# A change to a kernel

A Trainium2 kernel in Tile for eight cores. Each change is traced through the code before it is run; then its result is given, and at the end why.

## The inputs

From the reference program:

~~~python
kernel_name = 'mk_xattn_ffn_d2_seqx_r4_0dec0f'
~~~

The reference program's inputs, by name, type and shape, before any split over the cores:

~~~text
x: bfloat16 [4, 512, 512]
ctx_1024: bfloat16 [4, 512, 256]
L0_xattn_Wq: bfloat16 [128, 256]
L0_xattn_bq: bfloat16 [128]
L0_xattn_Wk: bfloat16 [128, 256]
L0_xattn_bk: bfloat16 [128]
L0_ffn_router_w: bfloat16 [512, 16]
L0_ffn_gate_w: bfloat16 [16, 512, 192]
L0_ffn_up_w: bfloat16 [16, 512, 192]
L0_ffn_down_w: bfloat16 [16, 192, 512]
L1_xattn_in_proj_w: bfloat16 [512, 256]
L1_xattn_conv_w: bfloat16 [512, 1, 4]
L1_xattn_conv_b: bfloat16 [512]
L1_xattn_x_proj_w: bfloat16 [48, 512]
L1_xattn_dt_proj_w: bfloat16 [512, 16]
L1_xattn_dt_proj_b: bfloat16 [512]
L1_xattn_A_log: bfloat16 [512, 16]
L1_xattn_D: bfloat16 [512]
L1_ffn_gate_w: bfloat16 [8, 512]
L1_ffn_w1: bfloat16 [8, 512, 2048]
L1_ffn_b1: bfloat16 [8, 2048]
L1_ffn_w2: bfloat16 [8, 2048, 512]
L1_ffn_b2: bfloat16 [8, 512]
~~~

## The kernel

This version passes the check below.

~~~python
import concourse.bass as bass
from concourse import mybir
from concourse.bass import RemoteDMATransfer
from concourse.libnrt import (
    PhysicalAddress,
    get_dma_mask_from_physical,
    logical_to_physical_core_id,
)
from concourse.masks import make_identity
FP32 = mybir.dt.float32
BF16 = mybir.dt.bfloat16
FP16 = mybir.dt.float16
U32 = mybir.dt.uint32
AF = mybir.ActivationFunctionType
ALU = mybir.AluOpType
AX = mybir.AxisListType
ET = mybir.EngineType
GROUP = [list(range(8))]
def input_shard_spec():
    bb = ("core_a", "core_b")
    return {
        "x": (bb, "hbm", None),
        "ctx_1024": (bb, None, None),
        "L1_xattn_dt_proj_w": ("hbm", None),
        "L1_xattn_dt_proj_b": ("hbm",),
        "L1_xattn_A_log": ("hbm", None),
        "L1_xattn_D": ("hbm",),
    }
def _phys(arm, rank):
    lg = arm.logical - arm.logical % 8 + rank
    return logical_to_physical_core_id(lg, arm.node_id_4, trn_type="TRN2")
def _engines(src, dst, taken, count):
    free = get_dma_mask_from_physical(src, dst) & ~taken
    mine = [e for e in range(16) if free >> e & 1][:count]
    assert len(mine) == count, (src, dst, hex(free))
    return sum(1 << e for e in mine)
def kernel(tc, ins, outs):
    nc = tc.nc
    out = outs[0]
    V, S, G, T = nc.vector, nc.scalar, nc.gpsimd, nc.tensor
    pid = nc.sync.partition_id()
    half = pid % 2
    own_row = nc.sync.snap(half * 256)
    oth_row = nc.sync.snap(256 - half * 256)
    from contextlib import ExitStack, nullcontext
    es = ExitStack()
    const = es.enter_context(tc.tile_pool(name="const", bufs=1))
    keep = es.enter_context(tc.tile_pool(name="keep", bufs=1))
    small = es.enter_context(tc.tile_pool(name="small", bufs=2))
    big = ExitStack()
    wpool = big.enter_context(tc.tile_pool(name="wpool", bufs=4))
    spool = big.enter_context(tc.tile_pool(name="spool", bufs=3))
    dpool = big.enter_context(tc.tile_pool(name="dpool", bufs=8))
    front = big.enter_context(tc.tile_pool(name="front", bufs=1))
    ps_mm = es.enter_context(tc.tile_pool(name="ps_mm", bufs=3, space=bass.MemoryType.PSUM))
    ps_tr = es.enter_context(tc.tile_pool(name="ps_tr", bufs=1, space=bass.MemoryType.PSUM))
    ps_acc = es.enter_context(tc.tile_pool(name="ps_acc", bufs=1, space=bass.MemoryType.PSUM))
    Gx = keep.tile([128, 4, 256], BF16, name="Gx")
    parts = keep.tile([1, 8, 8], FP32, name="parts")
    allo = [keep.tile([128, 8, w], BF16, name=f"allo{i}") for i, w in enumerate((512, 256, 256))]
    cc = es.enter_context(tc.collective(replica_groups=GROUP, shared_outs=[Gx[:], parts[:]] + [t[:] for t in allo], sems=5))
    gw, uw, dw = ins["L0_ffn_gate_w"], ins["L0_ffn_up_w"], ins["L0_ffn_down_w"]
    dwf = dw[:, :, :].rearrange("e f d -> (e f) d")
    def load_pair(j):
        gu = wpool.tile([128, 2, 2, 768], BF16, name="gu")
        nc.sync.dma_start(out=gu[:, 0, :, :], in_=gw[2 * j:2 * j + 2, :, :].rearrange("e (p k) f -> p e (k f)", k=4))
        nc.sync.dma_start(out=gu[:, 1, :, :], in_=uw[2 * j:2 * j + 2, :, :].rearrange("e (p k) f -> p e (k f)", k=4))
        dn = wpool.tile([128, 3, 512], BF16, name="dn")
        nc.sync.dma_start(out=dn[:], in_=dwf[384 * j:384 * j + 384, :].rearrange("(c p) d -> p c d", p=128))
        return gu, dn
    def transposes(tag, srcs, ident, dt):
        pool = ps_tr if tag == "trp" else (ps_mm if tag == "mm" else ps_acc)
        rows = srcs[0].shape[0]
        cols = srcs[0].shape[1]
        t = pool.tile([128, 1024 if dt != FP32 else 512], dt, name=tag, tag=tag)
        for i, s in enumerate(srcs):
            T.transpose(t[0:cols, i * rows:(i + 1) * rows], s, ident[0:rows, 0:rows])
        return t[0:cols, 0:len(srcs) * rows]
    front_order = tc.manual_schedule(engines={ET.PE, ET.Activation, ET.DVE, ET.SP})
    front_order.__enter__()
    idf = const.tile([128, 128], FP32, name="idf")
    make_identity(nc, idf[:])
    ctx_sb = front.tile([128, 4, 256], BF16, name="ctx_sb")
    inw = front.tile([128, 4, 256], BF16, name="inw")
    w_in = ins["L1_xattn_in_proj_w"]
    cw = const.tile([128, 4, 4], BF16, name="cw")
    w_cv = ins["L1_xattn_conv_w"]
    prm = front.tile([16, 128], BF16, name="prm")
    xpw = front.tile([48, 2, 256], BF16, name="xpw")
    w_xp = ins["L1_xattn_x_proj_w"]
    w_cb = ins["L1_xattn_conv_b"]
    dtw = const.tile([128, 2, 16], BF16, name="dtw")
    alog = const.tile([128, 2, 16], BF16, name="alog")
    wqk = front.tile([128, 2, 256], BF16, name="wqk")
    xs = front.tile([128, 2, 512], BF16, name="xs")
    rtw = const.tile([128, 4, 16], BF16, name="rtw")
    g8 = const.tile([8, 512], BF16, name="g8")
    b1a = const.tile([128, 128], BF16, name="b1a")
    b2a = const.tile([8, 512], BF16, name="b2a")
    with nc.allow_non_contiguous_dma(reason="small parameter loads"):
        nc.sync.dma_start(out=ctx_sb[:], in_=ins["ctx_1024"][:, :, :].rearrange("o (c p) d -> p (o c) d", p=128))
        nc.scalar.dma_start(out=wqk[:, 0, :], in_=ins["L0_xattn_Wq"][:, :])
        nc.scalar.dma_start(out=wqk[:, 1, :], in_=ins["L0_xattn_Wk"][:, :])
        nc.sync.dma_start(out=inw[:, 0:2, :], in_=w_in[bass.ds(own_row, 256), :].rearrange("(c p) d -> p c d", p=128))
        nc.sync.dma_start(out=inw[:, 2:4, :], in_=w_in[bass.ds(oth_row, 256), :].rearrange("(c p) d -> p c d", p=128))
        nc.scalar.dma_start(out=prm[8:9, :], in_=ins["L0_xattn_bq"][:].rearrange("(o p) -> o p", o=1))
        nc.scalar.dma_start(out=prm[9:10, :], in_=ins["L0_xattn_bk"][:].rearrange("(o p) -> o p", o=1))
        nc.sync.dma_start(out=cw[:, 0:2, :], in_=w_cv[bass.ds(own_row, 256), :, :].rearrange("(c p) o k -> p c (o k)", p=128))
        nc.sync.dma_start(out=cw[:, 2:4, :], in_=w_cv[bass.ds(oth_row, 256), :, :].rearrange("(c p) o k -> p c (o k)", p=128))
        nc.sync.dma_start(out=prm[0:2, :], in_=w_cb[bass.ds(own_row, 256)].rearrange("(c p) -> c p", p=128))
        nc.sync.dma_start(out=prm[2:4, :], in_=w_cb[bass.ds(oth_row, 256)].rearrange("(c p) -> c p", p=128))
        nc.scalar.dma_start(out=prm[4:6, :], in_=ins["L1_xattn_dt_proj_b"][:].rearrange("(c p) -> c p", p=128))
        nc.scalar.dma_start(out=prm[6:8, :], in_=ins["L1_xattn_D"][:].rearrange("(c p) -> c p", p=128))
        nc.sync.dma_start(out=xpw[:, 0, :], in_=w_xp[:, bass.ds(own_row, 256)])
        nc.sync.dma_start(out=xpw[:, 1, :], in_=w_xp[:, bass.ds(oth_row, 256)])
        nc.sync.dma_start(out=xs[:], in_=ins["x"][:, :, :].rearrange("o (m p) d -> p (o m) d", p=128))
        nc.sync.dma_start(out=dtw[:], in_=ins["L1_xattn_dt_proj_w"][:, :].rearrange("(c p) r -> p c r", p=128))
        nc.sync.dma_start(out=alog[:], in_=ins["L1_xattn_A_log"][:, :].rearrange("(c p) n -> p c n", p=128))
        nc.sync.dma_start(out=rtw[:], in_=ins["L0_ffn_router_w"][:, :].rearrange("(p k) e -> p k e", k=4))
    wts = [load_pair(0), load_pair(1)]
    S.preload_act_table_set("silu_and_others")
    warm = front.tile([128, 512], BF16, name="warm", tag="xdh")
    V.memset(warm[:], 0.0)
    idb = const.tile([128, 128], BF16, name="idb")
    V.tensor_copy(idb[:], idf[:])
    idh = const.tile([128, 128], FP16, name="idh")
    V.tensor_copy(idh[:], idf[:])
    xi = front.tile([128, 4, 516], FP16, name="xi")
    V.memset(xi[:, :, 0:4], 0.0)
    mhalf = const.tile([128, 2], FP32, name="mhalf")
    V.memset(mhalf[:], -0.5)
    epst = const.tile([128, 1], FP32, name="epst")
    V.memset(epst[:], 1e-5)
    ones = const.tile([128, 128], FP32, name="ones")
    V.memset(ones[:], 1.0)
    def mm_tile():
        return ps_mm.tile([128, 512], FP32, name="mm", tag="mm")
    def acc_tile(tag):
        return ps_acc.tile([128, 512], FP32, name=tag, tag=tag)
    pw = acc_tile("ya1")
    for i in range(7):
        T.matmul(pw[:], lhsT=warm[:, 0:128], rhs=warm[:], start=True, stop=True)
    def ln_stats(src):
        mv = small.tile([128, 2, 2], FP32, name="mv")
        for m in range(2):
            st = small.tile([128, 6], FP32, name="st")
            V.bn_stats(st[:], src[:, m, :])
            V.bn_aggr(mv[:, m, :], st[:])
        rstd = small.tile([128, 2], FP32, name="rstd")
        V.tensor_scalar(out=rstd[:], in0=mv[:, :, 1], scalar1=1e-5, scalar2=None, op0=ALU.add)
        G.tensor_tensor(out=rstd[:], in0=rstd[:], in1=mhalf[:], op=ALU.pow)
        nm = small.tile([128, 2], FP32, name="nm")
        V.scalar_tensor_tensor(out=nm[:], in0=mv[:, :, 0], scalar=-1.0, in1=rstd[:], op0=ALU.mult, op1=ALU.mult)
        return mv, rstd, nm
    ctxT = front.tile([128, 2, 512], BF16, name="ctxT")
    inT = front.tile([128, 2, 512], BF16, name="inT")
    tp = transposes("trp", [ctx_sb[:, c, k * 128:(k + 1) * 128] for k in range(2) for c in range(4)], idb, BF16)
    V.tensor_copy(ctxT[:].rearrange("p a b -> p (a b)"), tp)
    wqkT = front.tile([128, 2, 2, 128], BF16, name="wqkT")
    tp = transposes("acc1", [wqk[:, j, k * 128:(k + 1) * 128] for j in range(2) for k in range(2)], idb, BF16)
    V.tensor_copy(wqkT[:].rearrange("p a b c -> p (a b c)"), tp)
    tp = transposes("acc0", [inw[:, c, k * 128:(k + 1) * 128] for c in range(2) for k in range(2)], idb, BF16)
    V.tensor_copy(inT[:, :, 0:256].rearrange("p k (c f) -> p c k f", c=2), tp.rearrange("p (c k f) -> p c k f", c=2, k=2))
    tp = transposes("trp", [inw[:, c, k * 128:(k + 1) * 128] for c in range(2, 4) for k in range(2)], idb, BF16)
    V.tensor_copy(inT[:, :, 256:512].rearrange("p k (c f) -> p c k f", c=2), tp.rearrange("p (c k f) -> p c k f", c=2, k=2))
    diag = front.tile([128, 4, 4, 128], FP16, name="diag")
    for c in range(4):
        G.tensor_tensor(out=diag[:, c, :, :], in0=idf[:].rearrange("p (o f) -> p o f", o=1).broadcast_to([128, 4, 128]),
                        in1=cw[:, c, :].rearrange("p (k o) -> p k o", o=1).broadcast_to([128, 4, 128]), op=ALU.mult)
    qk = front.tile([128, 2, 512], FP32, name="qk")
    pq = [acc_tile(f"acc{1 - j}") for j in range(2)]
    for j in range(2):
        for k in range(2):
            T.matmul(pq[j][:], lhsT=wqkT[:, j, k, :], rhs=ctxT[:, k, :], start=(k == 0), stop=(k == 1))
    prmT = const.tile([128, 16], FP32, name="prmT")
    for c in range(4):
        p = mm_tile()
        for k in range(2):
            T.matmul(p[:], lhsT=inT[:, k, c * 128:(c + 1) * 128], rhs=ctxT[:, k, :], start=(k == 0), stop=(k == 1))
        if c % 2 == 0:
            S.copy(xi[:, c, 4:516], p[:])
        else:
            V.tensor_copy(xi[:, c, 4:516], p[:])
        if c == 1:
            tp = transposes("ya0", [prm[0:10, :]], idb, BF16)
            V.tensor_copy(prmT[:, 0:10], tp)
    cb, dtb, Df, bqk = prmT[:, 0:4], prmT[:, 4:6], prmT[:, 6:8], prmT[:, 8:10]
    V.tensor_scalar(out=qk[:, 0, :], in0=pq[0][:], scalar1=bqk[:, 0:1], scalar2=None, op0=ALU.add)
    S.activation(qk[:, 1, :], pq[1][:], AF.Identity, bias=bqk[:, 1:2])
    xpT = const.tile([128, 4, 48], BF16, name="xpT")
    tp = transposes("ya0", [xpw[:, c // 2, (c % 2) * 128:(c % 2 + 1) * 128] for c in range(4)], idb, BF16)
    V.tensor_copy(xpT[:].rearrange("p a b -> p (a b)"), tp)
    dtT = const.tile([16, 256], FP32, name="dtT")
    u = keep.tile([128, 4, 512], FP16, name="u")
    pes, negmax = [None] * 4, [None] * 4
    def energy(mt):
        p = acc_tile(("acc0", "acc1", "ya0", "ya1")[mt])
        T.matmul(p[:], lhsT=qk[:, 0, mt * 128:(mt + 1) * 128], rhs=qk[:, 1, :], start=True, stop=True)
        nmx = small.tile([128, 1], FP32, name=f"nmx{mt}")
        V.tensor_reduce(out=nmx[:], in_=p[:], axis=AX.X, op=ALU.max, negate=True)
        pes[mt], negmax[mt] = p, nmx
    PT = front.tile([128, 4, 512], FP16, name="PT")
    sums, probs = [None] * 4, [None] * 4
    def softmax_exp(mt):
        pe = front.tile([128, 512], FP16, name="pe", bufs=2)
        sm = small.tile([128, 1], FP32, name=f"sm{mt}")
        S.activation(pe[:], pes[mt][:], AF.Exp, bias=negmax[mt][:], accum_out=sm[:])
        sums[mt], probs[mt] = sm, pe
    def softmax_norm(mt):
        rs = small.tile([128, 1], FP32, name="rs")
        V.reciprocal(rs[:], sums[mt][:])
        ph = front.tile([128, 512], FP16, name="ph", bufs=2)
        V.tensor_scalar(out=ph[:], in0=probs[mt][:], scalar1=rs[:], scalar2=None, op0=ALU.mult)
        probs[mt] = ph
    def softmax_transpose(mt):
        t = transposes("trp" if mt % 2 == 0 else "mm", [probs[mt][:, k * 128:(k + 1) * 128] for k in range(4)], idh, FP16)
        src = t.rearrange("p (k j) -> p k j", k=4)
        if mt % 2 == 0:
            V.tensor_copy(PT[:, :, mt * 128:(mt + 1) * 128], src)
        else:
            S.copy(PT[:, :, mt * 128:(mt + 1) * 128], src)
    def warm_pe(n):
        for _ in range(n):
            T.matmul(acc_tile("acc0")[:], lhsT=idb[:], rhs=ctxT[:, 0, :], start=True, stop=True)
    xT = front.tile([128, 4, 256], BF16, name="xT", tag="ctx_sb")
    for c in range(4):
        p = mm_tile()
        for k in range(4):
            T.matmul(p[:], lhsT=diag[:, c, k, :], rhs=xi[:, c, 1 + k:513 + k], start=(k == 0), stop=(k == 3))
        S.activation(u[:, c, :], p[:], AF.Silu, bias=cb[:, c:c + 1])
        if c == 0:
            tp = transposes("trp", [dtw[:, k, :] for k in range(2)], idb, BF16)
            V.tensor_copy(dtT[:], tp)
        if c == 1:
            tp = transposes("trp", [xs[:, m, k * 128:(k + 1) * 128] for k in range(4) for m in range(2)], idb, BF16)
            V.tensor_copy(xT[:].rearrange("p a b -> p (a b)"), tp)
            mv1, rstd1, nm1 = ln_stats(xs)
            x1 = keep.tile([128, 2, 512], FP32, name="x1")
    S.preload_act_table_set("natural_log_exp_and_others")
    energy(0)
    pxd = mm_tile()
    for c in range(4):
        T.matmul(pxd[0:48, :], lhsT=xpT[:, c, :], rhs=u[:, c, :], start=(c == 0), stop=(c == 3))
    energy(1)
    xdf = front.tile([16, 512], FP32, name="xdf")
    S.copy(xdf[:], pxd[0:16, :])
    xdh = front.tile([48, 512], FP16, name="xdh", tag="xdh")
    V.tensor_copy(xdh[:], pxd[0:48, :])
    bc_dram = nc.dram_tensor("bc_scratch", [32, 512], FP16)
    nc.sync.dma_start(out=bc_dram[:, :], in_=xdh[16:48, :])
    BC = keep.tile([128, 2, 16, 512], FP16, name="BC")
    for n0, w in ((0, 2), (2, 2), (4, 4), (8, 4), (12, 4)):
        for j in range(2):
            nc.sync.dma_start(
                out=BC[:, j, n0:n0 + w, :].rearrange("p a b -> p (a b)"),
                in_=bc_dram[j * 16 + n0:j * 16 + n0 + w, :].rearrange("a b -> (a b)").rearrange("(o f) -> o f", o=1).broadcast_to([128, w * 512]),
            )
    wts += [load_pair(2), load_pair(3)]
    nc.sync.dma_start(out=g8[:], in_=ins["L1_ffn_gate_w"][:, :])
    nc.sync.dma_start(out=b1a[:], in_=ins["L1_ffn_b1"][:, :].rearrange("e (c p) -> (e c) p", p=128))
    nc.sync.dma_start(out=b2a[:], in_=ins["L1_ffn_b2"][:, :])
    dt = keep.tile([128, 2, 512], FP32, name="dt")
    du = keep.tile([128, 2, 512], BF16, name="du")
    Aneg = const.tile([128, 2, 16], FP32, name="Aneg")
    S.activation(Aneg[:], alog[:], AF.Exp)
    V.tensor_scalar(out=Aneg[:], in0=Aneg[:], scalar1=-1.0, scalar2=None, op0=ALU.mult)
    softmax_exp(0)
    softmax_exp(1)
    softmax_norm(0)
    softmax_norm(1)
    pd = [mm_tile() for _ in range(2)]
    for c in range(2):
        T.matmul(pd[c][:], lhsT=dtT[:, c * 128:(c + 1) * 128], rhs=xdf[:], start=True, stop=True)
    softmax_transpose(0)
    def softplus(c):
        ex = dpool.tile([128, 512], FP32, name="dA", tag="dA")
        S.activation(ex[:], pd[c][:], AF.Abs, bias=dtb[:, c:c + 1])
        rl = dpool.tile([128, 512], FP32, name="dA", tag="dA")
        S.activation(rl[:], pd[c][:], AF.Relu, bias=dtb[:, c:c + 1])
        S.activation(ex[:], ex[:], AF.Exp, scale=-1.0)
        lg = dpool.tile([128, 512], FP32, name="dA", tag="dA")
        S.activation(lg[:], ex[:], AF.Ln, bias=1.0)
        return ex, rl, lg
    def softplus_fix(c, ex, rl, lg, mid=None):
        t1 = front.tile([128, 512], FP32, name="t1", tag=("xi", "diag")[c])
        E = V if c == 0 else G
        E.tensor_scalar(out=t1[:], in0=ex[:], scalar1=-0.5, scalar2=1.0, op0=ALU.mult, op1=ALU.add)
        E.tensor_tensor(out=t1[:], in0=t1[:], in1=ex[:], op=ALU.mult)
        if mid:
            mid()
        mk = front.tile([128, 512], mybir.dt.uint8, name="mk")
        V.tensor_scalar(out=mk[:], in0=ex[:], scalar1=2.0 ** -9, scalar2=None, op0=ALU.is_lt)
        V.copy_predicated(lg[:], mk[:], t1[:])
        E.tensor_tensor(out=dt[:, c, :], in0=rl[:], in1=lg[:], op=ALU.add)
        E.tensor_tensor(out=du[:, c, :], in0=dt[:, c, :], in1=u[:, c, :], op=ALU.mult)
    sp0 = softplus(0)
    energy(2)
    energy(3)
    softmax_transpose(1)
    softmax_exp(2)
    softmax_exp(3)
    warm_pe(5)
    sp1 = softplus(1)
    def mid():
        softmax_norm(2)
        softmax_norm(3)
        softmax_transpose(2)
        softmax_transpose(3)
    softplus_fix(0, *sp0, mid=mid)
    for m in range(2):
        S.activation(x1[:, m, :], xs[:, m, :], AF.Identity, bias=nm1[:, m:m + 1])
    softplus_fix(1, *sp1)
    mv2 = small.tile([128, 2, 2], FP32, name="mv")
    rstd2 = small.tile([128, 2], FP32, name="rstd")
    nm2 = small.tile([128, 2], FP32, name="nm")
    x2n = front.tile([128, 2, 512], FP16, name="x2n", tag="inw")
    x2T = keep.tile([128, 4, 256], FP16, name="x2T")
    for m in range(2):
        p = mm_tile()
        for k in range(4):
            T.matmul(p[:], lhsT=xT[:, k, m * 128:(m + 1) * 128], rhs=PT[:, k, :], start=(k == 0), stop=(k == 3))
        V.scalar_tensor_tensor(out=x1[:, m, :], in0=p[:], scalar=rstd1[:, m:m + 1], in1=x1[:, m, :], op0=ALU.mult, op1=ALU.add)
        st = small.tile([128, 6], FP32, name="st")
        V.bn_stats(st[:], x1[:, m, :])
        V.bn_aggr(mv2[:, m, :], st[:])
        S.activation(rstd2[:, m:m + 1], mv2[:, m, 1:2], AF.Ln, bias=epst[:])
        S.activation(rstd2[:, m:m + 1], rstd2[:, m:m + 1], AF.Exp, scale=-0.5)
    acc = [acc_tile(f"acc{m}") for m in range(2)]
    for m in range(2):
        T.matmul(acc[m][:], lhsT=idf[:], rhs=x1[:, m, :], start=True, stop=False)
    for m in range(2):
        V.scalar_tensor_tensor(out=nm2[:, m:m + 1], in0=mv2[:, m, 0:1], scalar=-1.0, in1=rstd2[:, m:m + 1], op0=ALU.mult, op1=ALU.mult)
        V.tensor_scalar(out=x2n[:, m, :], in0=x1[:, m, :], scalar1=rstd2[:, m:m + 1], scalar2=nm2[:, m:m + 1], op0=ALU.mult, op1=ALU.add)
        t = transposes("trp" if m == 0 else "mm", [x2n[:, m, :].rearrange("p (q k) -> p k q", k=4)[:, k, :] for k in range(4)], idh, FP16)
        if m == 0:
            S.copy(x2T[:, :, 0:128], t.rearrange("p (k q) -> p k q", k=4))
        else:
            V.tensor_copy(x2T[:, :, 128:256], t.rearrange("p (k q) -> p k q", k=4))
    comb = keep.tile([128, 2, 16], FP32, name="comb")
    plg = mm_tile()
    t8 = small.tile([128, 2, 8], FP32, name="t8")
    nmr = small.tile([128, 2], FP32, name="nmr")
    den = small.tile([128, 2], FP32, name="den")
    es_ = small.tile([128, 2, 16], FP32, name="es_")
    lgr = small.tile([128, 2, 16], FP32, name="lgr")
    for m in range(2):
        for k in range(4):
            T.matmul(plg[:, m * 16:(m + 1) * 16], lhsT=x2T[:, k, m * 128:(m + 1) * 128], rhs=rtw[:, k, :], start=(k == 0), stop=(k == 3))
    V.tensor_copy(lgr[:].rearrange("p m e -> p (m e)"), plg[:, 0:32])
    for m in range(2):
        V.max(t8[:, m, :], lgr[:, m, :])
    V.tensor_scalar(out=nmr[:], in0=t8[:, :, 0], scalar1=-1.0, scalar2=None, op0=ALU.mult)
    for m in range(2):
        S.activation(es_[:, m, :], lgr[:, m, :], AF.Exp, bias=nmr[:, m:m + 1])
    for m in range(2):
        V.scalar_tensor_tensor(out=es_[:, m, :], in0=lgr[:, m, :], scalar=t8[:, m, 1:2], in1=es_[:, m, :], op0=ALU.is_ge, op1=ALU.mult)
    V.tensor_reduce(out=den[:], in_=es_[:], axis=AX.X, op=ALU.add)
    V.reciprocal(den[:], den[:])
    for m in range(2):
        routed = V.tensor_scalar(out=comb[:, m, :], in0=es_[:, m, :], scalar1=den[:, m:m + 1], scalar2=0.5, op0=ALU.mult, op1=ALU.mult)
    front_order.__exit__(None, None, None)
    ya = [ps_acc.tile([128, 512], FP32, name=f"ya{m}", tag=f"ya{m}") for m in range(2)]
    class Pair:
        def __init__(self, j):
            self.j = j
            self.gu, self.dn = wts[j] if j < 4 else load_pair(j)
            self.hh = spool.tile([128, 2, 384], BF16, name="hh", bufs=2)
            self.p = [[None, None], [None, None]]
            self.th, self.uc, self.s1 = [None] * 2, [None] * 2, [None] * 2
        def up(self, m, w):
            p = self.p[m][w] = mm_tile()
            for k in range(4):
                T.matmul(p[:, 0:384], lhsT=x2T[:, k, m * 128:(m + 1) * 128],
                         rhs=self.gu[:, w, :, k * 192:(k + 1) * 192], start=(k == 0), stop=(k == 3))
        def tanh(self, m):
            self.th[m] = spool.tile([128, 384], FP32, name="th", bufs=2)
            tanhs[:] = [S.activation(self.th[m][:], self.p[m][0][:, 0:384], AF.Tanh, scale=0.5)]
        def weigh(self, m):
            self.uc[m] = spool.tile([128, 384], BF16, name="uc", bufs=2)
            for e in range(2):
                S.activation(self.uc[m][:, e * 192:(e + 1) * 192], self.p[m][1][:, e * 192:(e + 1) * 192], AF.Copy,
                             scale=comb[:, m, 2 * self.j + e:2 * self.j + e + 1])
        def gate(self, m):
            self.s1[m] = spool.tile([128, 384], BF16, name="s1", bufs=2)
            V.scalar_tensor_tensor(out=self.s1[m][:], in0=self.th[m][:], scalar=1.0, in1=self.p[m][0][:, 0:384], op0=ALU.add, op1=ALU.mult)
        def product(self, m):
            V.tensor_tensor(out=self.hh[:, m, :], in0=self.s1[m][:], in1=self.uc[m][:], op=ALU.mult)
        def transpose(self):
            self.t = transposes("trp", [self.hh[:, m, c * 128:(c + 1) * 128] for m in range(2) for c in range(3)], idb, BF16)
        def copy(self):
            self.hT = spool.tile([128, 768], BF16, name="hT", bufs=2)
            S.copy(self.hT[:], self.t)
        def down(self):
            for c, m in [(c, m) for c in range(3) for m in range(2)] if self.j < 7 else [(c, m) for m in range(2) for c in range(3)]:
                T.matmul(acc[m][:], lhsT=self.hT[:, (m * 3 + c) * 128:(m * 3 + c + 1) * 128], rhs=self.dn[:, c, :],
                         start=False, stop=(self.j == 7 and c == 2))
    diagD = const.tile([128, 2, 128], FP16, name="diagD")
    for c in range(2):
        V.tensor_scalar(out=diagD[:, c, :], in0=idf[:], scalar1=Df[:, c:c + 1], scalar2=None, op0=ALU.mult)
    exps, tanhs = [], []
    pool_units = {(1, 1), (3, 1), (5, 0), (7, 0), (5, 1), (6, 1)}
    class Unit:
        def __init__(self, q, c):
            self.q, self.c, self.n, self.dA = q, c, 2 * q, [None] * 2
        def inp(self):
            c, n = self.c, self.n
            if n == 0:
                T.matmul(ya[c][:], lhsT=diagD[:, c, :], rhs=u[:, c, :], start=True, stop=False)
            self.db = spool.tile([128, 2, 512], BF16, name="db")
            if (self.q, c) == (0, 0):
                for i in range(2):
                    G.tensor_tensor(out=self.db[:, i, :], in0=du[:, c, :], in1=BC[:, 0, n + i, :], op=ALU.mult)
            else:
                G.tensor_tensor(out=self.db[:], in0=du[:, c:c + 1, :].broadcast_to([128, 2, 512]), in1=BC[:, 0, n:n + 2, :], op=ALU.mult)
        def exp(self, i):
            self.dA[i] = dpool.tile([128, 512], FP32, name="dA", tag="dA")
            exps[:] = [S.activation(self.dA[i][:], dt[:, self.c, :], AF.Exp, scale=Aneg[:, self.c, self.n + i:self.n + i + 1])]
        def scan(self, i):
            if i == 0:
                self.hs = spool.tile([128, 2, 512], BF16, name="hs", bufs=3)
            V.tensor_tensor_scan(self.hs[:, i, :], self.dA[i][:], self.db[:, i, :], 0.0, ALU.mult, ALU.add)
        def out(self):
            self.hc = spool.tile([128, 2, 512], BF16, name="hc", bufs=3)
            (G if (self.q, self.c) in pool_units else V).tensor_tensor(out=self.hc[:], in0=self.hs[:], in1=BC[:, 1, self.n:self.n + 2, :], op=ALU.mult)
        def sum(self):
            for i in range(2):
                T.matmul(ya[self.c][:], lhsT=idb[:], rhs=self.hc[:, i, :], start=False, stop=(self.n + i == 15))
    units = [(0, 0), (1, 0), (0, 1), (2, 0), (1, 1), (3, 0), (2, 1), (3, 1)] + [(q, c) for c in range(2) for q in range(4, 8)]
    units = [Unit(q, c) for q, c in units]
    for un in units[:2]:
        un.inp()
        for i in range(2):
            un.exp(i)
            un.scan(i)
        un.out()
        un.sum()
    rest = units[2:]
    AHEAD = 5
    with tc.issue_after(routed.ins), tc.manual_schedule(engines={ET.PE, ET.Activation, ET.DVE}):
        pairs = []
        sums = []
        scans = [(un, i) for un in rest for i in range(2)]
        done = issued = 0
        def issue_exp():
            nonlocal issued
            if issued < len(scans):
                un, i = scans[issued]
                if i == 0:
                    un.inp()
                un.exp(i)
                issued += 1
        outs_ = []
        def scan_next():
            nonlocal done
            if done == len(scans):
                return
            un, k = scans[done]
            un.scan(k)
            done += 1
            while outs_:
                v = outs_.pop(0)
                v.out()
                sums.append((t + (3 if (v.q, v.c) in pool_units else 1), v))
            if k == 1:
                outs_.append(un)
        for _ in range(AHEAD):
            issue_exp()
        for t in range(18):
            j, m = divmod(t, 2)
            if t < 16:
                if m == 0:
                    pairs.append(Pair(j))
                pairs[j].up(m, 0)
                pairs[j].tanh(m)
            if m == 1 and j >= 1:
                pairs[j - 1].down()
            if t < 16:
                pairs[j].up(m, 1)
            if 1 <= t <= 16:
                pairs[(t - 1) // 2].gate((t - 1) % 2)
            if t < 16:
                scan_next()
                pairs[j].weigh(m)
            if 1 <= t <= 16:
                pairs[(t - 1) // 2].product((t - 1) % 2)
            if m == 0 and 2 <= t <= 16:
                pairs[j - 1].transpose()
                pairs[j - 1].copy()
            issue_exp()
            while sums and sums[0][0] <= t:
                sums.pop(0)[1].sum()
            if t >= 16 or t % 2 == 1 or t in (0, 8):
                scan_next()
                issue_exp()
        while done < len(scans):
            scan_next()
        for v in outs_:
            v.out()
            sums.append((t, v))
        assert done == issued == len(scans)
        for _, un in sums:
            un.sum()
    with tc.issue_after(exps[0].ins), tc.issue_after(tanhs[0].ins):
        S.preload_act_table_set("silu_and_others")
    sz = front.tile([128, 2, 512], FP32, name="sz", tag="qk")
    x2 = keep.tile([128, 2, 512], FP32, name="x1", tag="x1")
    Pz = keep.tile([128, 2, 2, 256], BF16, name="Pz")
    for m in range(2):
        S.copy(x2[:, m, :], acc[m][:])
    mv3 = small.tile([128, 2, 2], FP32, name="mv")
    rstd3 = small.tile([128, 2], FP32, name="rstd")
    nm3 = small.tile([128, 2], FP32, name="nm")
    for m in range(2):
        st = small.tile([128, 6], FP32, name="st")
        V.bn_stats(st[:], acc[m][:])
        V.bn_aggr(mv3[:, m, :], st[:])
        V.tensor_scalar(out=rstd3[:, m:m + 1], in0=mv3[:, m, 1:2], scalar1=1e-5, scalar2=None, op0=ALU.add)
        G.tensor_tensor(out=rstd3[:, m:m + 1], in0=rstd3[:, m:m + 1], in1=mhalf[:, 0:1], op=ALU.pow)
    for m in range(2):
        V.scalar_tensor_tensor(out=nm3[:, m:m + 1], in0=mv3[:, m, 0:1], scalar=-1.0, in1=rstd3[:, m:m + 1], op0=ALU.mult, op1=ALU.mult)
        zs = S.activation(sz[:, m, :], acc[m][:], AF.Silu, scale=rstd3[:, m:m + 1], bias=nm3[:, m:m + 1])
        V.tensor_tensor(out=Pz[:, :, m, :], in0=ya[m][:].rearrange("p (a b) -> p a b", a=2),
                        in1=sz[:, m, :].rearrange("p (a b) -> p a b", a=2), op=ALU.mult)
    with tc.issue_after(zs.ins):
        S.preload_act_table_set("gelu_apprx_tanh_and_others")
    big.close()
    if True:
        for arm in tc.SwitchCoreId([ET.Pool], n=512):
            r = arm.logical % 8
            h = r % 2
            ps = _phys(arm, r)
            taken = 0
            tr = []
            for q in (r, r ^ 1):
                pd = _phys(arm, q)
                mask = _engines(ps, pd, taken, 8)
                taken |= mask
                pa = PhysicalAddress.from_phys(pd, node_id=arm.node_id_4)
                tr.append(RemoteDMATransfer(
                    dma_engine_mask=mask,
                    srcs=[Pz[:, q % 2, :, :]],
                    dsts=[bass.Dst(Gx[:, 2 * h:2 * h + 2, :], rid=pa.rid, pnc=pa.pnc, write_sem=cc.sems[0].sem)],
                ))
            cc.remote_dma_fused(tr)
        cc.wait_inc(cc.sems[0], 16, acquire=[Gx[:]])
    gT = const.tile([128, 4, 8], BF16, name="gT")
    V.tensor_copy(gT[:].rearrange("p a b -> p (a b)"), transposes("mm", [g8[:, k * 128:(k + 1) * 128] for k in range(4)], idb, BF16))
    b1T = const.tile([128, 128], FP32, name="b1T")
    V.tensor_copy(b1T[:], transposes("mm", [b1a[:]], idb, BF16))
    x3 = keep.tile([128, 2, 512], FP32, name="x3", tag="dt")
    mv4 = small.tile([128, 2, 2], FP32, name="mv")
    rstd4 = small.tile([128, 2], FP32, name="rstd")
    nm4 = small.tile([128, 2], FP32, name="nm")
    x4n = keep.tile([128, 2, 512], FP16, name="x4n")
    x4T = keep.tile([128, 4, 256], FP16, name="x4T")
    px = [mm_tile() for m in range(2)]
    plg4 = acc_tile("acc0")
    for m in range(2):
        T.matmul(px[m][:], lhsT=idf[:], rhs=x2[:, m, :], start=True, stop=False)
    for m in range(2):
        for c in range(4):
            T.matmul(px[m][:, c * 128:(c + 1) * 128], lhsT=Gx[:, c, m * 128:(m + 1) * 128], rhs=idb[:], start=False, stop=(c == 3))
        st = small.tile([128, 6], FP32, name="st")
        V.bn_stats(st[:], px[m][:])
        V.bn_aggr(mv4[:, m, :], st[:])
        V.tensor_scalar(out=rstd4[:, m:m + 1], in0=mv4[:, m, 1:2], scalar1=1e-5, scalar2=None, op0=ALU.add)
        G.tensor_tensor(out=rstd4[:, m:m + 1], in0=rstd4[:, m:m + 1], in1=mhalf[:, 0:1], op=ALU.pow)
    for m in range(2):
        V.scalar_tensor_tensor(out=nm4[:, m:m + 1], in0=mv4[:, m, 0:1], scalar=-1.0, in1=rstd4[:, m:m + 1], op0=ALU.mult, op1=ALU.mult)
        if m == 0:
            S.activation(x4n[:, m, :], px[m][:], AF.Identity, scale=rstd4[:, m:m + 1], bias=nm4[:, m:m + 1])
        else:
            V.tensor_scalar(out=x4n[:, m, :], in0=px[m][:], scalar1=rstd4[:, m:m + 1], scalar2=nm4[:, m:m + 1], op0=ALU.mult, op1=ALU.add)
        t = transposes("trp" if m == 0 else "acc1", [x4n[:, m, k * 128:(k + 1) * 128] for k in range(4)], idh, FP16)
        if m == 0:
            S.copy(x4T[:, :, 0:128], t.rearrange("p (k q) -> p k q", k=4))
        else:
            V.tensor_copy(x4T[:, :, 128:256], t.rearrange("p (k q) -> p k q", k=4))
        for k in range(4):
            T.matmul(plg4[:, m * 8:(m + 1) * 8], lhsT=x4T[:, k, m * 128:(m + 1) * 128], rhs=gT[:, k, :], start=(k == 0), stop=(k == 3))
    for m in range(2):
        S.copy(x3[:, m, :], px[m][:])
    lgt = keep.tile([128, 2, 8], FP32, name="lgt")
    V.tensor_copy(lgt[:].rearrange("p m e -> p (m e)"), plg4[:, 0:16])
    psum_l = acc_tile("ya0")
    for m in range(2):
        T.matmul(psum_l[0:1, 0:8], lhsT=ones[:, 0:1], rhs=lgt[:, m, :], start=(m == 0), stop=(m == 1))
    part = keep.tile([1, 8], FP32, name="part")
    V.tensor_copy(part[:], psum_l[0:1, 0:8])
    if True:
        cc.remote_dma_broadcast_einops(parts[:], part[:], remote_sem=cc.sems[1], repeat="R p c -> S p R c")
        cc.wait_inc(cc.sems[1], 16, acquire=[parts[:]])
    pb = acc_tile("ya1")
    sel = []
    pbm = T.matmul(pb[:, 0:64], lhsT=ones[0:1, :], rhs=parts[:].rearrange("p r e -> p (r e)"), start=True, stop=True)
    tot = small.tile([128, 8], FP32, name="tot")
    V.tensor_reduce(out=tot[:], in_=pb[:, 0:64].rearrange("p (r e) -> p e r", r=8), axis=AX.X, op=ALU.add)
    top = small.tile([128, 8], FP32, name="top")
    V.max(top[:], tot[:])
    idx = small.tile([128, 8], U32, name="idx")
    V.max_index(idx[:], top[:], tot[:])
    fp = ExitStack()
    fw = fp.enter_context(tc.tile_pool(name="fw", bufs=2))
    fh = fp.enter_context(tc.tile_pool(name="fh", bufs=2))
    W1, W2 = ins["L1_ffn_w1"], ins["L1_ffn_w2"]
    w1s = [fw.tile([128, 4, 2048], BF16, name="w1t") for _ in range(2)]
    w2s = [fw.tile([128, 16, 512], BF16, name="w2t") for _ in range(2)]
    for i in range(2):
        sel.append(nc.sync.value_load(idx[0:1, i:i + 1], min_val=0, max_val=7))
        src = W1[bass.ds(sel[i], 1), :, :].rearrange("o (k p) f -> p (o k) f", p=128)
        for lo, hi in ((0, 256), (256, 512), (512, 1024), (1024, 1536), (1536, 2048)) if i == 0 else ((0, 1024), (1024, 2048)):
            nc.sync.dma_start(out=w1s[i][:, :, lo:hi], in_=src[:, :, lo:hi])
    for i in range(2):
        src = W2[bass.ds(sel[i], 1), :, :].rearrange("o (c p) d -> p (o c) d", p=128)
        for q in range(4):
            nc.sync.dma_start(out=w2s[i][:, q * 4:(q + 1) * 4, :], in_=src[:, q * 4:(q + 1) * 4, :])
    pw2 = acc_tile("acc0")
    with tc.issue_after(pbm.ins):
        for i in range(9):
            T.matmul(pw2[:], lhsT=idh[:], rhs=x4n[:, 0, :], start=True, stop=True)
    rw = keep.tile([128, 2, 2], FP32, name="rw")
    ls, b1f, b2l = [], [], []
    for i in range(2):
        oh = small.tile([128, 8], FP32, name="oh")
        V.tensor_scalar(out=oh[:], in0=tot[:], scalar1=top[:, i:i + 1], scalar2=None, op0=ALU.is_equal)
        bm = small.tile([128, 16, 8], FP32, name="bm")
        V.tensor_tensor(out=bm[:], in0=b1T[:].rearrange("p (e c) -> p c e", e=8),
                        in1=oh[:].rearrange("p (o e) -> p o e", o=1).broadcast_to([128, 16, 8]), op=ALU.mult)
        b1i = small.tile([128, 16], FP32, name=f"b1f{i}")
        V.tensor_reduce(out=b1i[:], in_=bm[:], axis=AX.X, op=ALU.add)
        b1f.append(b1i)
        po = ps_mm.tile([128, 512], FP32, name="mm", tag="mm")
        T.transpose(po[0:8, 0:128], oh[:], idf[:])
        bl = small.tile([8, 128], BF16, name=f"b2l{i}")
        V.tensor_copy(bl[:], po[0:8, 0:128])
        b2l.append(bl)
        lsi = small.tile([128, 2, 8], FP32, name=f"lsi{i}")
        for m in range(2):
            V.tensor_tensor(out=lsi[:, m, :], in0=lgt[:, m, :], in1=oh[:], op=ALU.mult)
        li = small.tile([128, 2], FP32, name=f"li{i}")
        V.tensor_reduce(out=li[:], in_=lsi[:], axis=AX.X, op=ALU.add)
        ls.append(li)
    df = small.tile([128, 2], FP32, name="df")
    V.tensor_tensor(out=df[:], in0=ls[0][:], in1=ls[1][:], op=ALU.subtract)
    th = small.tile([128, 2], FP32, name="th2")
    S.activation(th[:], df[:], AF.Tanh, scale=0.5)
    V.tensor_scalar(out=rw[:, 0, :], in0=th[:], scalar1=0.5, scalar2=0.5, op0=ALU.mult, op1=ALU.add)
    V.tensor_scalar(out=rw[:, 1, :], in0=th[:], scalar1=-0.5, scalar2=0.5, op0=ALU.mult, op1=ALU.add)
    hs_ = []
    for i in range(2):
        h = fh.tile([128, 16, 256], BF16, name="h")
        for f in range(16):
            p = ps_mm.tile([128, 512], FP32, name="mm", tag="mm")
            for k in range(4):
                T.matmul(p[:, 0:256], lhsT=w1s[i][:, k, f * 128:(f + 1) * 128], rhs=x4T[:, k, :], start=(k == 0), stop=(k == 3))
            S.activation(h[:, f, :], p[:, 0:256], AF.Gelu_apprx_tanh, bias=b1f[i][:, f:f + 1])
        hs_.append(h)
    ov = out[:, :, :].rearrange("b (h m p) f -> p (b h) m f", p=128, m=2)
    for g, (m, lo, w) in enumerate(((0, 0, 512), (1, 0, 256), (1, 256, 256))):
        fin = keep.tile([128, w], BF16, name=f"fin{g}")
        prev = x3[:, m, lo:lo + w]
        for i in range(2):
            y = ps_mm.tile([128, 512], FP32, name="mm", tag="mm")
            T.matmul(y[:, 0:w], lhsT=b2l[i][:], rhs=b2a[:, lo:lo + w], start=True, stop=False)
            for f in range(16):
                T.matmul(y[:, 0:w], lhsT=hs_[i][:, f, m * 128:(m + 1) * 128], rhs=w2s[i][:, f, lo:lo + w], start=False, stop=(f == 15))
            if i == 0:
                o = fh.tile([128, 512], FP32, name="o1")
                dst = o[:, 0:w]
            else:
                dst = fin[:]
            V.scalar_tensor_tensor(out=dst, in0=y[:, 0:w], scalar=rw[:, i, m:m + 1], in1=prev, op0=ALU.mult, op1=ALU.add)
            prev = dst
        for arm in tc.SwitchCoreId([ET.Pool, ET.SP], n=512):
            r = arm.logical % 8
            ps = _phys(arm, r)
            pd = _phys(arm, 0)
            cnt = 8
            if r != 0:
                pa = PhysicalAddress.from_phys(pd, node_id=arm.node_id_4)
                cc.remote_dma_fused([RemoteDMATransfer(
                    dma_engine_mask=_engines(ps, pd, 0, cnt), srcs=[fin[:]],
                    dsts=[bass.Dst(allo[g][:, r, :], rid=pa.rid, pnc=pa.pnc, write_sem=cc.sems[2 + g].sem)])])
            else:
                nc.sync.dma_start(out=ov[:, 0, m, lo:lo + w], in_=fin[:])
                cc.wait_inc(cc.sems[2 + g], 7 * cnt, acquire=[allo[g][:]])
                nc.sync.dma_start(out=ov[:, 1:8, m, lo:lo + w], in_=allo[g][:, 1:8, :])
    fp.close()
    es.close()
~~~

## The check

Each version is built for the chip and then run in the instruction-level simulator with its race detector on. The run must end, and the outputs must be finite and agree with the reference within bounds. A version can fail by a data race, a semaphore race, a deadlock, NaN or inf, wrong values, a read of memory that it has not written, or a refusal by the build. The simulator fills memory that was never written with NaN and refuses most reads of bytes that still belong to an earlier tile. Tile gives a tile its slot at its first write; tiles of one tag take their slots in the order in which the code first writes them, while other ready work may be reordered; a deadlock over slots is found when the kernel is built.

## Change 1, to the kernel above

~~~diff
--- before.py
+++ after.py
@@ -219,9 +219,10 @@
             V.tensor_copy(PT[:, :, mt * 128:(mt + 1) * 128], src)
         else:
             S.copy(PT[:, :, mt * 128:(mt + 1) * 128], src)
-    def warm_pe(n):
+    def warm_pe(n, bank=None):
+        p = bank or acc_tile("acc0")
         for _ in range(n):
-            T.matmul(acc_tile("acc0")[:], lhsT=idb[:], rhs=ctxT[:, 0, :], start=True, stop=True)
+            T.matmul(p[:], lhsT=idb[:], rhs=ctxT[:, 0, :], start=True, stop=True)
     xT = front.tile([128, 4, 256], BF16, name="xT", tag="ctx_sb")
     for c in range(4):
         p = mm_tile()
@@ -328,6 +329,7 @@
     acc = [acc_tile(f"acc{m}") for m in range(2)]
     for m in range(2):
         T.matmul(acc[m][:], lhsT=idf[:], rhs=x1[:, m, :], start=True, stop=False)
+    warm_pe(7, mm_tile())
     for m in range(2):
         V.scalar_tensor_tensor(out=nm2[:, m:m + 1], in0=mv2[:, m, 0:1], scalar=-1.0, in1=rstd2[:, m:m + 1], op0=ALU.mult, op1=ALU.mult)
         V.tensor_scalar(out=x2n[:, m, :], in0=x1[:, m, :], scalar1=rstd2[:, m:m + 1], scalar2=nm2[:, m:m + 1], op0=ALU.mult, op1=ALU.add)
@@ -427,14 +429,14 @@
                 T.matmul(ya[self.c][:], lhsT=idb[:], rhs=self.hc[:, i, :], start=False, stop=(self.n + i == 15))
     units = [(0, 0), (1, 0), (0, 1), (2, 0), (1, 1), (3, 0), (2, 1), (3, 1)] + [(q, c) for c in range(2) for q in range(4, 8)]
     units = [Unit(q, c) for q, c in units]
-    for un in units[:2]:
+    for un in units[:1]:
         un.inp()
         for i in range(2):
             un.exp(i)
             un.scan(i)
         un.out()
         un.sum()
-    rest = units[2:]
+    rest = units[1:]
     AHEAD = 5
     with tc.issue_after(routed.ins), tc.manual_schedule(engines={ET.PE, ET.Activation, ET.DVE}):
         pairs = []
@@ -472,6 +474,8 @@
                     pairs.append(Pair(j))
                 pairs[j].up(m, 0)
                 pairs[j].tanh(m)
+                if t == 1:
+                    warm_pe(7, ps_tr.tile([128, 512], FP32, name="trp", tag="trp"))
             if m == 1 and j >= 1:
                 pairs[j - 1].down()
             if t < 16:
@@ -489,7 +493,7 @@
             issue_exp()
             while sums and sums[0][0] <= t:
                 sums.pop(0)[1].sum()
-            if t >= 16 or t % 2 == 1 or t in (0, 8):
+            if t >= 16 or t % 2 == 1 or t in (4, 8, 12):
                 scan_next()
                 issue_exp()
         while done < len(scans):
~~~

### Trace

1. The diff, hunk by hunk.
 - `warm_pe` gains `bank`. It now takes one PSUM tile per call instead of a new `acc0` tile per matmul.
 - `warm_pe(7, mm_tile())` follows the `acc` identity matmuls. It touches tag `mm` (3 bufs), `idb` and `ctxT`.
 - `units[:1]` and `rest = units[1:]` move unit (1,0) into the manually ordered loop. `scans` grows from 28 to 30.
 - At `t == 1`, seven matmuls go into a `trp` tile (1 buf).
 - The even trips with a second scan change from `(0, 8)` to `(4, 8, 12)`. This shifts the times of `out()` and `sum()`, and so the use of tags `db`, `hs`, `hc` (3 bufs each) and `dA` (8 bufs).

2. `warm_pe(5)`. Does a single `acc0` tile break anything? The previous `acc0` tile is the energy tile of `mt` 0, read by `V.tensor_reduce` and by `softmax_exp(0)`, both earlier in the code. The next is `acc[0]`, first written later. All five matmuls use `start=True`, so nothing accumulates. `bank or acc_tile("acc0")` depends on the truth value of a tile object, whose class is not printed; a plain object is true. That is left open.

3. The `mm` warm tile. The order of `mm` tiles is: transposes of `mt` 1 and 3, two `p` tiles of the `xT` product, the warm tile, the `m == 1` transpose, `plg`. The warm tile needs the slot of the `mt` 3 transpose, whose reader `S.copy(PT...)` comes earlier. Nothing reads the warm tile, so it is released after its own matmuls. `ctxT` was filled by `V.tensor_copy(ctxT[:]...)`, and no other tile names its tag (`xT` takes `ctx_sb`). The operands are BF16 in SBUF and the output is one FP32 bank, which is legal for TensorE. Closed.

4. The `trp` warm tile at `t == 1`. The preceding `trp` tile is the `m == 0` transpose of `x2n`, read by `S.copy(x2T[:, :, 0:128], ...)` in the front section. The following one is `pairs[0].transpose()` at t=2. One slot serves them in turn. `ctxT` is still live, because `big.close()` comes later. Closed.

5. `ya` starts. Unit (0,0) still starts `ya[0]` ahead of the loop. Unit (0,1) starts `ya[1]` in its `inp()`, called in the initial `AHEAD` issues and before any sum on `ya[1]`. `sums` is popped from the front, so (7,0) and (7,1) remain the last sums of their banks. Closed.

6. Scan count. The main `scan_next` runs at t=0..15, giving 16. The second runs at odd t up to 15 (8), at 4, 8, 12 (3), and at 16, 17 (2). The total is 29; `while done < len(scans)` adds the 30th. Issues reach the cap of 30, so the assertion holds.

7. `dA` and `db`. Each main scan precedes its issue, so issue of scan s sees `done` at s-4 after the initial five. `dA` therefore holds at most five pending tiles against 8 slots. `inp()` of unit u of `rest` needs the `db` of unit u-3, whose last scan is 2u-5; at s=2u the scans up to 2u-5 are already emitted. The initial issue of unit 2 reuses the slot of unit (0,0), whose scans come first. Closed.

8. Can `hc` run out of its 3 slots? Number `rest` as R0=(1,0), R1=(0,1), R2=(2,0), R3=(1,1) pool, R4=(3,0), R5=(2,1), R6=(3,1) pool, R7=(4,0), R8=(5,0) pool, R9=(6,0), R10=(7,0) pool, R11=(4,1). `out()` of Rk is emitted in the call that makes scan 2k+2. Its sum is due at t+1, or at t+3 for a pool unit, and leaves in queue order.
 Scans done at the end of t=0..13: 1, 3, 4, 6, 8, 10, 11, 13, 15, 17, 18, 20, 22, 24.
 - t=1..5: outs R0, R1, R2, R3; sums R0 at 2, R1 at 4, R2 at 5.
 - t=6: out R4 (scan 10). t=7: out R5 (scan 12). R3, R4, R5 wait, which is 3 tiles. t=8 pops all three.
 - t=8: out R6, due 11. t=9: out R7. t=11, main scan 18: out R8, due 14, making three tiles; then R6 and R7 are popped.
 - t=12, main scan 20: out R9, due 13 but behind R8.
 - t=13, main scan 22: out R10, due 16. Nothing is popped, because R8 is due at 14. Held: R8, R9, R10.
 - t=14, main scan 24: out R11, a fourth `hc`, emitted before that trip's pops.

9. Does the fourth tile merely wait, or is there a cycle? At t=14 the DVE order is `gate` of trip 13, then scan 24, `out` of R11 (not in `pool_units`, so on V), then `pairs[6].product(1)`. The PE order is the two `up` calls, then `pairs[6].transpose()`, then the popped sums of R8 and R9.
 - `out` of R11 waits for an `hc` slot; the earliest release is the sum of R8.
 - That sum stands on PE behind `pairs[6].transpose()`.
 - The transpose reads `self.hh[:, m, ...]` for m=0 and 1, and the m=1 half is written by `pairs[6].product(1)`.
 - That product stands on DVE behind `out` of R11.
 `tc.manual_schedule(engines={ET.PE, ET.Activation, ET.DVE})` fixes both orders, so neither engine can step around its neighbour. The ring closes.

10. Would the same count condemn the kernel before the change? There the units are S0=(0,1), S1=(2,0) and so on, with scans done 2, 4, 5, 7, 8, 10, 11, 13, 15, 17, 18, 20, 21, 23, 24, 26 at t=0..15. S7=(5,0) is emitted at t=9 and due 12, S8 at t=11, S9 at t=12: three held, and S7 and S8 are popped at t=12. S10 comes out at t=13 and S11 at t=15, again three held before the pop. At the tail S11, S12, S13 are three. The old count never exceeds 3, so it agrees with `bufs=3`.

11. `hs`. R11 needs one free slot, and that of R8 is released by `out` of R8 at t=11. This is no separate fault.

12. The warm-up matmuls and the scan arithmetic close. The `hc` ring at t=14 does not: four tiles are needed where three slots exist, and the release lies behind the blocked engine. It rests on fixed orders, so it holds on every schedule and should be found when the slots are assigned at build. The forecast is a deadlock.

Verdict before the run: it deadlocks (chance of passing: 4 in 100).

### Result

The version deadlocked.

~~~text
concourse.bass_interp.DeadlockException: Deadlock detected!
Tile hc_1142 (needed by I-1143, InstTensorTensor from kernel.py::426) is waiting for a slot of tag 'hc' (without tag= or offset=, a tile's tag is its name) of pool 'spool' (bufs=3); all of that tag's slots are held by hc_1024, hc_1063, hc_1107.
If the tiles on a line above must be live at the same time, raise bufs= for their tag or give some of them another tag.
Core 0, ins I-1147, InstTensorTensor from kernel.py::389 deadlocked waiting for instruction I-1143, InstTensorTensor from kernel.py::426 to start in instruction I-1147
Core 0, ins I-1152, InstMatmult from kernel.py::77 deadlocked waiting for instruction I-1147, InstTensorTensor from kernel.py::389 to complete in instruction I-1152
Core 0, ins I-1153, InstMatmult from kernel.py::77 deadlocked waiting for instruction I-1147, InstTensorTensor from kernel.py::389 to complete in instruction I-1153
Core 0, ins I-1153, InstMatmult from kernel.py::77 deadlocked waiting for instruction I-1152, InstMatmult from kernel.py::77 to start in instruction I-1153
Core 0, ins I-1154, InstMatmult from kernel.py::77 deadlocked waiting for instruction I-1153, InstMatmult from kernel.py::77 to start in instruction I-1154
Core 0, ins I-1156, InstTensorCopy from kernel.py::394 deadlocked waiting for instruction I-1152, InstMatmult from kernel.py::77 to complete in instruction I-1156
Core 0, ins I-1156, InstTensorCopy from kernel.py::394 deadlocked waiting for instruction I-1153, InstMatmult from kernel.py::77 to complete in instruction I-1156
Core 0, ins I-1156, InstTensorCopy from kernel.py::394 deadlocked waiting for instruction I-1
~~~

## Trying a fix

Step 9 found this: I-1143 (line 426, `out`) needs `hc_1142` while `hc_1024`, `hc_1063`, `hc_1107` fill bufs=3, matching R8 to R10; I-1147 (389) is `product`, I-1152 and I-1153 (77) transposes. Due sums must precede each trip's scans; the message is cut at I-1156.

~~~diff
--- before.py
+++ after.py
@@ -483,4 +483,6 @@
             if 1 <= t <= 16:
                 pairs[(t - 1) // 2].gate((t - 1) % 2)
+            while sums and sums[0][0] <= t:
+                sums.pop(0)[1].sum()
             if t < 16:
                 scan_next()
@@ -492,6 +494,4 @@
                 pairs[j - 1].copy()
             issue_exp()
-            while sums and sums[0][0] <= t:
-                sums.pop(0)[1].sum()
             if t >= 16 or t % 2 == 1 or t in (4, 8, 12):
                 scan_next()
~~~

At t=14 the sums of R8 and R9 now precede `out` of R11 and `pairs[6].transpose()`, leaving R10 and R11 held. At t=15 R10, R11, R12 make three; at the tail R12, R13, R14 do. A due sum reads only `hc` from an earlier trip, so no new ring should form. Bank order, due times and SBUF size stay unchanged. The remaining risk is a second fault that this deadlock hid. Chance of passing: 89 in 100.

The patched version passed the check.

The run confirms that the patched order builds and passes the simulator; it was not run on a chip. The patch cures the ring and keeps every hunk of the change. In a trip that has both, the due sums now stand on PE before `transpose()`. "Due sums must precede each trip's scans" is too strong: at t=14, the sum of R8 ahead of `pairs[6].transpose()` already opens the ring. Raising `bufs=3` of `hc` is another place, untested.

## Why change 1 failed

A slot of `hc` is free again only after the `sum()` that reads it, and `tc.manual_schedule` fixes the PE and DVE orders. That sum may therefore not stand behind PE work that needs DVE work queued after the waiting `out()`. Before the change, the due sums were popped early enough for three slots to suffice, though they stood behind `transpose()` in the trips that have one.

On a chip. The build stops while the instructions are being ordered, so no program exists and nothing reaches a chip.

The trace in hindsight. The forecast of a deadlock was right. Steps 8 and 9 decided it, and they hold. The pass of the patched version bears out that the warm-up matmuls were not what stopped the build, for it keeps them. Step 2 left `bank or acc_tile("acc0")` open because the tile class is not printed; the pass shows that a tile handed in was used, since a new `acc0` tile there would have waited for the bank of `acc[0]`, which later matmuls on the same engine still need. No second fault showed.

To carry over. When units are moved into a manually ordered loop or its scan trips are shifted, recount the live tiles of each tag per trip. Include the head-of-queue delay in `sums`, and check whether the release stands behind work that the blocked engine must still do.
